# A change to a kernel

A Trainium2 kernel in raw Bass. Each change is traced through the code before it is run; then its result is given, and at the end why.

## The inputs

From the reference program:

~~~python
kernel_name = 'mk_lm_tower_d2_tok_ids512_r4_522131'
~~~

The reference program's inputs, by name, type and shape:

~~~text
x: int32 [64, 256]
L0_tok_weight: float32 [8000, 128]
L0_attn_Wqkv: float32 [384, 128]
L0_attn_temperature: float32 [8, 1, 1]
L0_attn_Wproj: float32 [128, 128]
L0_attn_bproj: float32 [128]
L0_ffn_W_router: float32 [128, 32]
L0_ffn_b_router: float32 [32]
L0_ffn_W_up: float32 [8, 128, 341]
L0_ffn_b_up: float32 [8, 341]
L0_ffn_W_down: float32 [32, 341, 128]
L0_ffn_b_down: float32 [32, 128]
L1_attn_Wq: float32 [128, 1024]
L1_attn_Wk: float32 [128, 1024]
L1_attn_Wv: float32 [128, 1024]
L1_attn_Wo: float32 [1024, 128]
L1_attn_bo: float32 [128]
L1_ffn_gate_w: float32 [128, 8]
L1_ffn_gate_b: float32 [8]
L1_ffn_w1: float32 [8, 128, 256]
L1_ffn_b1: float32 [8, 256]
L1_ffn_w2: float32 [8, 256, 128]
L1_ffn_b2: float32 [8, 128]
~~~

## The kernel

This version passes the check below. Parts that the changes do not touch are left out, as marked.

~~~python
from contextlib import ExitStack
import concourse.bass as bass
from concourse import mybir
F32 = mybir.dt.float32
F16 = mybir.dt.float16
F32R = mybir.dt.float32r
BF16 = mybir.dt.bfloat16
U32 = mybir.dt.uint32
U16 = mybir.dt.uint16
I32 = mybir.dt.int32
ALU = mybir.AluOpType
ACT = mybir.ActivationFunctionType
AX = mybir.AxisListType
P = 128
C = 128
NTOK = 64 * 256
NT = NTOK // P
TG = 4
# ... lines 19 to 25 left out
ROW = C + E0
# ... lines 27 to 30 left out
PORTS = ((0, 14), (14, 22), (22, 27), (27, 30), (30, 32))
NKA = 3
NK = len(PORTS)
XR, WR, YR = 11, 8, 4
REGS = [(g1 - g0) * TG * P + UT for g0, g1 in PORTS]
AREAS = [E1 * (r + UT) for r in REGS]
BASES = [sum(AREAS[:k]) for k in range(NK)]
NUNS = [2 * TG * (g1 - g0) + E1 for g0, g1 in PORTS]
# ... lines 39 to 45 left out
def portion(g):
    return [k for k, (g0, g1) in enumerate(PORTS) if g0 <= g < g1][0]
def place_steps():
    steps, at, ends, slot = [], {}, [], 0
    for k, (g0, g1) in enumerate(PORTS):
# ... lines 51 to 61 left out
    def __init__(self, eng, sem, base=0):
        self.eng, self.sem, self.base, self.n = eng, sem, base, 0
# ... lines 64 to 68 left out
def lm_tower(nc, x, L0_tok_weight, L0_attn_Wqkv, L0_attn_temperature, L0_attn_Wproj, L0_attn_bproj,
# ... lines 70 to 72 left out
    with ExitStack() as ctx:
        def sb(name, shape, dt=F32):
            return ctx.enter_context(nc.sbuf_tensor(name, shape, dt))
        def sem(name):
            return ctx.enter_context(nc.semaphore(name))
        bank = [ctx.enter_context(nc.psum_tensor(f"bank{n}", [P, 512], F32)) for n in range(8)]
        hbuf = nc.dram_tensor("hbuf", (NTOK, C), F32).ap()
        xrow = nc.dram_tensor("xrow", (NTOK, ROW), F32).ap()
# ... lines 81 to 134 left out
        xr = sb("xr", [P, 2, TG, ROW])
# ... lines 136 to 139 left out
        bproj3 = sb("bproj3", [P, TG * C], BF16)
        brout3 = sb("brout3", [P, TG * E0], BF16)
        pa = sb("pa", [P, NT, E0])
        kb = sb("kb", [P, NG * P])
        lanes = sb("lanes", [P, P])
        before = sb("before", [P, P])
        slot16 = sb("slot16", [P, CAP], F16)
        slotc = sb("slotc", [P, TG])
        junk = sb("junk", [P, NG * P], BF16)
        half16 = vo_place[:, 0:2].rearrange("p k n -> p (k n)").bitcast(U16)
        thr = sb("thr", [P, 1])
        thrh = sb("thrh", [P, 1])
        thrw = sb("thrw", [P, 2], U32)
        cand = sb("cand", [P, 2])
        keep = sb("keep", [P, 1])
        need = sb("need", [P, 1])
        cnt = sb("cnt", [P, 1])
        cnta = sb("cnta", [P, 1])
        lanesh = mtemp
        lanes16 = sb("lanes16", [P, P], BF16)
        candc = sb("candc", [P, 1])
        quota = sb("quota", [P, 1])
        diag = sb("diag", [E0, 2, E0])
        tq = sb("tq", [P, 2, E0])
        pc = sb("pc", [P, E0, P])
        xg_more = pc[:, 0:4 * TG].rearrange("p (q j) c -> p q j c", q=4)
        def xg_at(g):
            return xg[:, g % 8] if g % 8 < 4 else xg_more[:, g % 8 - 4]
        def probs_of(p):
            return xr[:, p, :, C:ROW]
        sel = sb("sel", [P, 2, P])
        cum = sb("cum", [P, 2, P])
        base = sb("base", [P, 2])
        edge = sb("edge", [P, 2])
        tab = sb("tab", [P, P + 1], F16)
        from0 = sb("from0", [P, CAP], F16)
        oneh = sb("oneh", [P, CAP], F16)
# ... lines 177 to 183 stand in the diff
        bupT = sb("bupT", [P, 3, 8])
        bupg = sb("bupg", [P, 3])
        wdn = sb("wdn", [P, 2, 3, C])
        ac = sb("ac", [P, 3, TG * P])
        gate = sb("gate", [P, 2, TG])
        ye = sb("ye", [P, 2, TG, C])
        identb = sb("identb", [P, P], BF16)
        causal = sb("causal", [P, 3 * P])
        wT = sb("wT", [P, 3, C])
        wqk = sb("wqk", [P, H1, C])
        wvo = sb("wvo", [P, H1, C])
        bo = sb("bo", [P, C])
        hx = sb("hx", [P, 2, 2, C])
        hb = sb("hb", [P, 2, 2, C])
        h3 = sb("h3", [P, 2, 2, C])
        st3 = sb("st3", [P, 2, 6])
        mv3 = sb("mv3", [P, 2, 2])
        r3 = sb("r3", [P, 3, 2])
        xn3 = sb("xn3", [P, 2, C])
        xT3 = sb("xT3", [P, 2, 2 * P])
        gT = sb("gT", [P, 2, 4 * P])
        vo = vo_place[:].rearrange("p (q j) n -> p q j n", q=2)
        nmax = sb("nmax", [P, 4, 2])
        rsum = sb("rsum", [P, 4, 2])
        rinv = sb("rinv", [P, 4, 2])
        pr_flat = pr_place[:].rearrange("p k n -> p (k n)")
        pr = pr_flat[:, 0:15 * P].rearrange("p (k n) -> p k n", k=5)
        prT = pr_flat[:, 15 * P:21 * P].rearrange("p (k n) -> p k n", k=2)
        w1s = pa[:, 0:64].rearrange("p j e -> p (j e)").rearrange("p (x f) -> p x f", x=E1)
        w2s = pa[:, 64:128].rearrange("p j e -> p (j e)").rearrange("p (x k m) -> p x (k m)", x=E1, k=2)
        gw = sb("gw", [P, E1])
        gb = sb("gb", [P, E1])
        b1n = sb("b1n", [E1, F1])
        b1T = sb("b1T", [P, E1, 2])
        which = sb("which", [P, E1])
        beforeb = sb("beforeb", [P, P], BF16)
        onesb = sb("onesb", [P, P], BF16)
# ... lines 221 to 241 left out
        padrow = sb("padrow", [P, XW])
        ends = sb("ends", [1, NK, E1], U32)
        ui = sb("ui", [P, NK], I32)
        uf = sb("uf", [P, NK])
        row0f = sb("row0f", [P, NK, E1])
        nun = sb("nun", [P, E1])
        nuni = sb("nuni", [P, E1], U32)
        cun = sb("cun", [P, E1])
        past = sb("past", [P, E1])
        ux = sb("ux", [P, 1])
        ur = sb("ur", [P, 1])
        unit_x = sb("unit_x", [P, NK], U32)
        unit_r = sb("unit_r", [P, NK], U32)
        pcf = pc[:].rearrange("p e t -> p (e t)")
        b2s = pcf[:, 3072:4096].rearrange("p (x c) -> p x c", x=E1)
        xu = kb[:, 2592:2592 + XR * XW].rearrange("p (u c) -> p u c", u=XR)
        wu = pa[:].rearrange("p j e -> p (j e)")[:, 0:6 * WB].rearrange("p (u c) -> p u c", u=6)
        wu_more = sb("wu_more", [P, 2, WB])
        xTu = pcf[:, 0:256].rearrange("p (u t) -> p u t", u=2)
        hTu = pcf[:, 256:1024].rearrange("p (u k t) -> p u k t", u=3, k=2)
        yw = pcf[:, 1024:1280].rearrange("p (u c) -> p u c", u=2)
        yu = pcf[:, 1280:1792].rearrange("p (u c) -> p u c", u=YR)
        vof = vo_place[:].rearrange("p k n -> p (k n)")
        xu_end = pr_place[:].rearrange("p k n -> p (k n)")[:, 0:ER * XW].rearrange("p (u c) -> p u c", u=ER)
        wu_end = vof[:, 0:4 * WB].rearrange("p (u c) -> p u c", u=4)
        def xu_at(t):
            return xu[:, t % XR] if t < RING else xu_end[:, (t - RING) % ER]
        def wu_at(t):
            q = t % WR if t < RING else (t - RING) % ER
            return wu[:, q] if q < 6 else wu_more[:, q - 6] if q < WR else wu_end[:, q - WR]
        zx = junk[:].bitcast(F32).rearrange("p (q j c) -> p q j c", q=2, j=TG)
        h3x = pcf[:, 2048:3072].rearrange("p (q j c) -> p q j c", q=2, j=TG)
        res = pcf[:, 3072:4096].rearrange("p (q j c) -> p q j c", q=2, j=TG)
        with ExitStack() as early:
            def sbe(name, shape):
                return early.enter_context(nc.sbuf_tensor(name, shape, F32))
            wqn = sbe("wqn", [P, H1 * C])
# ... lines 279 to 287 stand in the diff
        prep_c = sem("prep_c")
        ids_ready = sem("ids_ready")
        idst_ready = sem("idst_ready")
        gathered = [[sem(f"gathered{w}{p}") for p in range(2)] for w in range(2)]
        root_ready = sem("root_ready")
        bias_step = sem("bias_step")
        xn_ready = sem("xn_ready")
        xT_mm = sem("xT_mm")
        xT_ready = sem("xT_ready")
        kv_mm = sem("kv_mm")
        kv_ready = sem("kv_ready")
        q_mm = sem("q_mm")
        q_ready = sem("q_ready")
        kvs_mm = sem("kvs_mm")
        md_ready = sem("md_ready")
        o_mm = sem("o_mm")
        o_ready = sem("o_ready")
        oT_mm = sem("oT_mm")
        oT_ready = sem("oT_ready")
        y_mm = sem("y_mm")
        h1_ready = sem("h1_ready")
        x2_ready = sem("x2_ready")
        x2T_mm = sem("x2T_mm")
        x2T_ready = sem("x2T_ready")
        lg_mm = sem("lg_mm")
        lg_sub = sem("lg_sub")
        lg_exp = sem("lg_exp")
        p_ready = sem("p_ready")
        pa_ready = sem("pa_ready")
        pT_mm = sem("pT_mm")
        pT_ready = sem("pT_ready")
        stored = [sem(f"stored{p}") for p in range(2)]
        stored_x = [sem(f"stored_x{p}") for p in range(2)]
        dve_step = sem("dve_step")
        lanes_s = sem("lanes_s")
        pcT_mm = sem("pcT_mm")
        pc_ready = sem("pc_ready")
# ... lines 325 to 327 left out
        cnt_act_ready = sem("cnt_act_ready")
        cand_ready = sem("cand_ready")
        cnt_mm = sem("cnt_mm")
        find_step = sem("find_step")
        diag_ready = sem("diag_ready")
        tq_mm = sem("tq_mm")
        tq_ready = sem("tq_ready")
        cum_ready = sem("cum_ready")
        base_mm = sem("base_mm")
        sel_step = sem("sel_step")
        oneh_ready = sem("oneh_ready")
        tab_mm = sem("tab_mm")
        idx_ready = sem("idx_ready")
        xe_in = [sem(f"xe_in{p}") for p in range(2)]
        xeT_mm = sem("xeT_mm")
        xeT_ready = sem("xeT_ready")
        wup_in = [sem(f"wup_in{p}") for p in range(2)]
        wdn_in = [sem(f"wdn_in{p}") for p in range(2)]
        up_mm = sem("up_mm")
        ac_ready = sem("ac_ready")
        dn_mm = sem("dn_mm")
        ye_ready = sem("ye_ready")
        added = [sem(f"added{p}") for p in range(2)]
        w_c = sem("w_c")
        masks_begun = sem("masks_begun")
        mask_set = sem("mask_set")
        wT_mm = sem("wT_mm")
        wT_ready = sem("wT_ready")
        fold_mm = sem("fold_mm")
        fold_ready = sem("fold_ready")
        h2_in = [sem(f"h2_in{p}") for p in range(2)]
        hb_ready = sem("hb_ready")
        prep_step = sem("prep_step")
        xn3_ready = sem("xn3_ready")
        xT3_mm = sem("xT3_mm")
        xT3_ready = sem("xT3_ready")
        part_ready = sem("part_ready")
# ... lines 365 to 370 stand in the diff
        max_ready = sem("max_ready")
        exp_ready = sem("exp_ready")
        rinv_ready = sem("rinv_ready")
        pr_ready = sem("pr_ready")
        prT_mm = sem("prT_mm")
        prT_ready = sem("prT_ready")
        head_mm = sem("head_mm")
        h3_ready = sem("h3_ready")
        h3_out = [sem(f"h3_out{p}") for p in range(2)]
        NB = NTOK // (2 * P)
        GBANK, VBANK, SBANK, TBANK, OBANK = 0, 2, (3, 4), 5, 1
        S_LAG, N_LAG, T_LAG, O_LAG = 1, 2, 4, 5
# ... lines 383 to 388 stand in the diff
        xn4_ready = sem("xn4_ready")
        xT4_mm = sem("xT4_mm")
        xT4_ready = sem("xT4_ready")
        gate_mm = sem("gate_mm")
        lg4_ready = sem("lg4_ready")
        gap_ready = sem("gap_ready")
        gap_exp = sem("gap_exp")
        mask_ready = sem("mask_ready")
        rank_mm = sem("rank_mm")
        rank_read = sem("rank_read")
        twice = sem("twice")
        pos_ready = sem("pos_ready")
        spread = sem("spread")
        padded = sem("padded")
        table_step = sem("table_step")
        table_ready = sem("table_ready")
        xu_in = [sem(f"xu_in{q}") for q in range(WR)]
        end_in = xu_in + [sem(f"end_in{q}") for q in range(WR, ER)]
        def end_there(j):
            q = j % ER
            return 32 * (j // ER + 1 + (len(range(q, RING, WR)) if q < WR else 0))
        xy_mm = sem("xy_mm")
        xTu_ready = sem("xTu_ready")
        bundled = sem("bundled")
        yw_ready = sem("yw_ready")
        upu_mm = sem("upu_mm")
        hTu_ready = sem("hTu_ready")
        yu_ready = sem("yu_ready")
        z_out = [sem(f"z_out{q}") for q in range(YR)]
        z_in = [sem(f"z_in{p}") for p in range(2)]
        res_step = sem("res_step")
        res_ready = sem("res_ready")
        out_done = [sem(f"out_done{p}") for p in range(2)]
        BIAS_STEPS = 20
        NU = E0 // 4
        NP = NG // 2
        def portion_of(t):
            return [k for k in range(NK) if UNIT0[k] <= t < UNIT0[k + 1]][0]
# ... lines 427 to 429 left out
        U = NB * H1
# ... lines 431 to 434 left out
        for t, u in SLOT_OF.items():
            early = u - 4 if t < RING + WR else max(u - 4 - min(3, (t - RING - WR + 2) // 2), (PORTS[portion_of(t)][1] + 1) * 2 * H1 + H1 + 1)
# ... lines 437 to 457 left out
        for k, (g0, g1) in enumerate(PORTS[:-1]):
# ... lines 459 to 461 left out
        assert list(RESULT_AT.values()) == list(range(PORTS[-1][0]))
# ... lines 463 to 474 left out
        def _(sp):
# ... lines 476 to 549 left out
            def pad_regions(k):
                g1 = PORTS[k][1]
# ... lines 552 to 584 left out
            def turn_result(c):
# ... lines 586 to 588 left out
                if c < NG:
                    k = portion(c)
                    if c == PORTS[k][0]:
                        for q in range(YR):
                            sp.wait_ge(z_out[q], given(UNIT0[k + 1], q))
                        for q in range(2):
                            sp.wait_ge(h3_out[q], 16 * PORTS[k][1])
# ... lines 596 to 603 left out
            for u in range(NI * 2 * H1):
# ... lines 605 to 608 left out
                if h == 1 and n + 2 < NB:
# ... lines 610 to 612 left out
                if h == O_LAG and 1 <= n <= NB:
# ... lines 614 to 616 left out
                for k in range(NK):
                    if (i, p, h) == (PORTS[k][1] + 1, 1, 4 if k < NK - 1 else 0):
# ... lines 619 to 623 left out
            for c in range(PORTS[NK - 1][0], NG + 2):
# ... lines 625 to 628 left out
        def _(pool):
# ... lines 630 to 712 left out
            def take(e, q):
# ... lines 714 to 716 left out
                for c in range(TG):
                    pool.indirect_dma_start(out=xe[:, p, c], out_offset=None, in_=xrow,
# ... lines 719 to 780 left out
            for u in range(NI * 2 * H1):
                n, h = u // H1, u % H1
                i, p = n // 2, n % 2
                if h == 0 and n < NB:
# ... lines 785 to 800 left out
        def _(act):
            act.wait_ge(consts, 7)
            act.wait_ge(prep_t, 5)
            act.activation(ids[:], bank[0][:, 0:P], ACT.Copy).then_inc(ids_ready, 1)
            act.activation(wqkvT[:], bank[1][:, 0:3 * C], ACT.Copy).then_inc(prep_c, 1)
            act.activation(wprojT[:], bank[2][:, 0:C], ACT.Copy).then_inc(prep_c, 1)
            act.wait_ge(prep_t, 7)
            act.activation(headc[:], bank[3][:, 0:H0], ACT.Copy).then_inc(prep_c, 1)
            act.activation(mtemp[:], bank[4][:, 0:P], ACT.Copy).then_inc(prep_c, 1)
# ... lines 810 to 821 left out
            def second_turned(g, p):
                act.wait_ge(x2T_mm, g + 1)
                act.activation(x2T[:, p], bank[4 * p + 3][:, :], ACT.Copy).then_inc(x2T_ready, 1)
# ... lines 825 to 827 left out
            def probs_turned(g, p):
                act.wait_ge(pT_mm, g + 1)
                act.activation(kb[:, bass.ds(g * P, P)], bank[4 * p + 3][:, 0:P], ACT.Copy).then_inc(pT_ready, 1)
            def one(v, w):
                i = 2 * v + w
                g0, r0 = 2 * i, 2 * (i - 1)
                for p in range(2):
                    act.wait_ge(xT_mm, g0 + p + 1)
                    act.activation(xT[:, p], bank[4 * p][:, :], ACT.Copy).then_inc(xT_ready, 1)
                for p in range(2):
                    for m in range(2):
# ... lines 839 to 841 left out
                        act.activation(vv[:, p, 2 * m:2 * m + 2, 0:C], b2[:, :, C:2 * C], ACT.Copy).then_inc(kv_ready, 1)
# ... lines 843 to 857 left out
                for p in range(2):
                    act.wait_ge(oT_mm, g0 + p + 1)
                    act.activation(oT[:, p], bank[4 * p + 1][:, :], ACT.Copy).then_inc(oT_ready, 1)
# ... lines 861 to 875 left out
            for k in range(0, 8, 2):
                act.wait_ge(pcT_mm, k + 1)
                act.activation(pc[:, 4 * k:4 * k + 4], bank[k][:, :].rearrange("p (e t) -> p e t", e=4), ACT.Copy).then_inc(pc_ready, 1)
            act.wait_ge(bup_mm, 1)
            act.activation(bupT[:, 0:2], bank[1][:, 0:16].rearrange("p (k u) -> p k u", k=2), ACT.Copy).then_inc(bup_ready, 1)
            act.activation(bupT[0:FCH[2], 2], bank[1][0:FCH[2], 16:24], ACT.Copy).then_inc(bup_ready, 1)
            words = kb[:].bitcast(U16)
            act.wait_ge(pT_ready, NG)
            act.activation(half16[:, HALF:2 * HALF], words[:, 2 * HALF + 1::2], ACT.Copy).then_inc(cnt_act_ready, 1)
            act.wait_ge(cnt_act_ready, 1)
            for b in range(COUNTS - 1):
# ... lines 887 to 890 left out
                if h < H1 and part == 1:
                    act.wait_ge(wT_mm, h + 1)
                    act.activation(wT[:], bank[2][:, 0:3 * C].rearrange("p (k c) -> p k c", k=3), ACT.Copy).then_inc(wT_ready, 1)
                if 1 <= h <= H1 and part == 0:
                    act.wait_ge(fold_mm, h)
                    act.activation(wqk[:, h - 1], bank[3][:, 0:C], ACT.Copy, scale=float(C) ** -0.5).then_inc(fold_ready, 1)
                    act.activation(wvo[:, h - 1], bank[3][:, C:2 * C], ACT.Copy).then_inc(fold_ready, 1)
                if b == 3 * H1 + 1:
                    act.wait_ge(bup_mm, 2)
                    act.activation(b1T[:].rearrange("p x k -> p k x"), bank[2][:, 0:2 * E1].rearrange("p (k x) -> p k x", k=2), ACT.Copy).then_inc(b1_ready, 1)
            act.wait_ge(bup_ready, 2)
            act.wait_ge(consts, 17)
            def rows_turned(e):
                act.wait_ge(xeT_mm, e + 1)
                act.activation(xeT[:], bank[0][:, :], ACT.Copy).then_inc(xeT_ready, 1)
            def hidden(v, last):
                if not first(v):
                    act.wait_ge(ac_ready, 12 * v)
                act.activation(bupg[:, 0:2], bupT[:, 0:2, bass.ds(v, 1)].rearrange("p k a -> p (k a)"), ACT.Copy).then_inc(bup_ready, 1)
                act.activation(bupg[0:FCH[2], 2:3], bupT[0:FCH[2], 2, bass.ds(v, 1)], ACT.Copy).then_inc(bup_ready, 1)
# ... lines 911 to 924 left out
            def turned(n, p):
                act.wait_ge(xT3_mm, n + 1)
                act.activation(xT3[:, p], bank[VBANK][:, 0:2 * P], ACT.Copy)
                act.activation(x_part[0][:, p], bank[VBANK][:, 0:2 * P], ACT.Copy).then_inc(xT3_ready, 1)
            def exps(u, h):
# ... lines 930 to 932 left out
                s2 = bank[SBANK[h % 2]]
                act.activation(pr[:, u % PRN, 0:P], s2[:, 0:P], ACT.Exp, bias=nmax[:, h % 4, 0:1],
                               accum_out=rsum[:, h % 4, 0:1])
                act.activation(pr[:, u % PRN, P:3 * P], s2[:, P:3 * P], ACT.Exp, bias=nmax[:, h % 4, 1:2],
                               accum_out=rsum[:, h % 4, 1:2]).then_inc(exp_ready, 1)
                if u + 2 < NB * H1:
                    set_mask(u + 2)
            def set_mask(u):
                if u >= 2:
                    act.wait_ge(exp_ready, u - 1)
                act.activation(bank[SBANK[u % 2]][:, 0:3 * P], causal[:], ACT.Copy).then_inc(mask_set, 1)
            act.wait_ge(fold_ready, 2 * H1)
            act.activation(wqk_part[0][:], wqk[:], ACT.Copy).then_inc(part_ready, 1)
            act.activation(wvo_part[0][:], wvo[:], ACT.Copy).then_inc(part_ready, 1)
# ... lines 947 to 950 left out
            def gates_turned(g):
                act.wait_ge(xT4_mm, g + 1)
                act.activation(xT4, bank[GBANK][:, :], ACT.Copy).then_inc(xT4_ready, 1)
# ... lines 954 to 956 left out
            def unit_step(c):
                x, up, down = STEPS[c]
                act.wait_ge(xy_mm, c + 1)
                if x is not None:
                    act.activation(xTu[:, x % 2], xy_bank(c)[:, 0:P], ACT.Copy).then_inc(xTu_ready, 1)
                if down is not None:
                    if down >= 2:
                        act.wait_ge(yu_ready, down - 1)
                    act.activation(yw[:, down % 2], xy_bank(c)[:, P:2 * P], ACT.Copy, scale=xu_at(down)[:, C:C + 1])\
                        .then_inc(yw_ready, 1)
                if up is not None:
                    act.wait_ge(upu_mm, up + 1)
                    for k in range(2):
                        ins = act.activation(hTu[:, up % 3, k], up_bank(c)[:, k * P:(k + 1) * P], ACT.Relu,
                                             bias=wu_at(up)[:, F1 + 2 * C + k:F1 + 2 * C + k + 1])
                    ins.then_inc(hTu_ready, 1)
            def load_weights(t):
                q = t - RING
                k = portion_of(t)
                j = t - UNIT0[k]
                act.wait_ge(yu_ready, t - (WR if q < WR else ER) + 1)
                e = act.value_load(unit_x[j:j + 1, k:k + 1], min_val=0, max_val=E1 - 1)
                act.dma_start(wu_at(t), bundle[bass.ds(e, 1)].rearrange("a p c -> (a p) c")).then_inc(end_in[q % ER], 16)
            def heads(i):
                for p in range(2):
                    n = 2 * i + p
                    for h in range(H1):
                        u = H1 * n + h
                        if u - 1 in STEP_AT:
                            unit_step(STEP_AT[u - 1])
                        for t in LOADS.get(u, ()):
                            if t >= RING and (t - RING) % 2:
                                if t - RING < WR:
                                    act.wait_ge(head_mm, U)
                                act.wait_ge(table_ready, portion_of(t) + 1)
                                load_weights(t)
                        if (p, h) == (1, 1) and gated(i - 1):
# ... lines 994 to 1000 stand in the diff
                                .then_inc(vo_ready, 1)
                        if h == 5 and n + 1 < NB:
                            turned(n + 1, 1 - p)
                        if there(u - S_LAG):
                            exps(u - S_LAG, (h - S_LAG) % H1)
                        if (p, h) == (1, 5) and gated(i - 1):
                            gaps(i - 1)
            for i in range(NI):
                heads(i)
        @block.vector
        def _(dve):
            dve.wait_ge(w_in, 16 * 7)
            dve.tensor_copy(idrowf[:], idrow[:]).then_inc(prep_c, 1)
            dve.wait_ge(consts, 7)
            dve.tensor_scalar(headt[:], head[:], temp[:, 0:1], None, ALU.mult).then_inc(prep_c, 1)
            def stats(src, a, steps):
                for j in range(TG):
                    steps.done(dve.bn_stats(st[:, a, j], src[:, j]))
                steps.wait()
                dve.nop(nofuse=True)
                for j in range(TG):
                    ins = dve.bn_aggr(mv[:, a, j], st[:, a, j])
                steps.done(ins)
            def three_parts(row, out, width):
                low = lg[:, 0].rearrange("p j e -> p (j e)")[:, 0:width]
                part = lg[:, 1].rearrange("p j e -> p (j e)")[:, 0:width]
                cut = junk[:, 0:width]
                src = row[:]
                for k in range(3):
                    bias.done(dve.tensor_copy(cut, src))
                    bias.wait()
                    if k == 0:
                        bias.done(dve.tensor_scalar(part, cut, ident[:, 0:1], None, ALU.mult))
                    else:
                        bias.done(dve.scalar_tensor_tensor(out=part, in0=cut, scalar=ident[:, k:k + 1], in1=part, op0=ALU.mult, op1=ALU.add))
                    bias.done(dve.tensor_tensor(low, src, cut, ALU.subtract))
                    bias.wait()
# ... lines 1038 to 1077 left out
            def router_max(g, p, steps):
# ... lines 1079 to 1082 left out
                dve.tensor_tensor(lg[:, p], sums, mx[:, p].unsqueeze(2).to_broadcast([P, TG, E0]), ALU.subtract)\
# ... lines 1084 to 1185 left out
            def settle(b, bit, k0):
                for k, (c0, c1) in enumerate(PIECES):
                    dve.tensor_scalar(junk[:, c0:c1], half16[:, c0:c1], keep[:, 0:1], cand[:, k0 % 2:k0 % 2 + 1], ALU.subtract, ALU.is_ge)\
# ... lines 1189 to 1275 left out
            def gates(e, p, n, guard):
# ... lines 1277 to 1279 left out
                n.done(dve.tensor_copy(gate[:, p], xe[:, p, :, bass.ds(C + e, 1)].rearrange("p c a -> p (c a)")))
# ... lines 1281 to 1329 left out
            def prep_norm(n, p):
# ... lines 1331 to 1333 left out
                for j in range(2):
                    ins = dve.tensor_scalar(xn3[:, j], hx[:, p, j], mv3[:, j, 0:1], r3[:, 0, j:j + 1], ALU.subtract, ALU.mult)
                ins.then_inc(xn3_ready, 1)
            def maxima(u, h):
                dve.wait_ge(s_mm, u + 1)
                s2 = bank[SBANK[h % 2]]
                dve.tensor_reduce(nmax[:, h % 4, 0:1], s2[:, 0:P], AX.X, ALU.max, negate=True)
                dve.tensor_reduce(nmax[:, h % 4, 1:2], s2[:, P:3 * P], AX.X, ALU.max, negate=True).then_inc(max_ready, 1)
# ... lines 1342 to 1373 left out
            def gate_norm(g):
# ... lines 1375 to 1378 left out
                for j in range(TG):
                    ins = dve.tensor_scalar(xr4s[g % 2][:, 0, j, 0:C], hh[:, j], mv4[:, j, 0:1], r4[:, 0, j:j + 1], ALU.subtract, ALU.mult)
                ins.then_inc(xn4_ready, 1)
            def gate_logits(g):
                dve.wait_ge(gate_mm, g + 1)
                dve.tensor_tensor(lg4[:], bank[GBANK][:, 0:TG * E1].rearrange("p (j x) -> p j x", j=TG),
                                  gb[:].unsqueeze(1).to_broadcast([P, TG, E1]), ALU.add).then_inc(lg4_ready, 1)
            def gate_top(g):
# ... lines 1387 to 1397 left out
                dve.tensor_tensor(gap[:], top[:, :, 1], top[:, :, 0], ALU.subtract).then_inc(gap_ready, 1)
# ... lines 1399 to 1440 left out
            for k, (w, part) in enumerate(((wqk, wqk_part), (wvo, wvo_part))):
                dve.wait_ge(part_ready, k + 1)
                dve.tensor_tensor(part[1][:], w[:], part[0][:].bitcast(F32), ALU.subtract).then_inc(parts_split, 1)
            def split(n, p):
                dve.wait_ge(xT3_ready, n + 1)
                dve.tensor_tensor(x_part[1][:, p], xT3[:, p], x_part[0][:, p].bitcast(F32), ALU.subtract).then_inc(parts_split, 1)
# ... lines 1447 to 1459 left out
            def table(k, r):
# ... lines 1461 to 1463 left out
                if r == 0:
                    n_.done(dve.tensor_copy(ends[0:1, k], nextrow[0:1, k]))
                    n_.done(dve.tensor_tensor(nun[:], nextrow[:, k], row0f[:, k], ALU.subtract))
# ... lines 1467 to 1497 left out
                p = c % 2
                dve.wait_ge(res_ready, c)
                dve.wait_ge(z_in[p], 32 * (c // 2 + 1))
                if c >= 2:
                    dve.wait_ge(out_done[p], 16 * (c // 2))
                dve.tensor_tensor(res[:, p], zx[:, p, :, 0:C], zx[:, p, :, C:2 * C], ALU.add).then_inc(res_step, 1)
                dve.wait_ge(res_step, c + 1)
                dve.tensor_tensor(res[:, p], res[:, p], h3x[:, p], ALU.add).then_inc(res_ready, 1)
            def slots(i):
                for p in range(2):
                    n = 2 * i + p
                    for h in range(H1):
                        u = H1 * n + h
                        if h in (1, 2, 3) and n + 1 < NB:
                            root = [prep_root, 5 * (h - 1), 1, 1]
                        elif p == 0 and h in (6, 7) and gated(i - 1):
                            root = [gate_root, 7 * (h - 6), 1, 2]
                        else:
                            root = [None, 0, 0, 0]
                        def root_step(root=root):
                            for _ in range(root[2]):
                                root[0](root[1])
                                root[1] += 1
                            root[2], root[3] = root[3], root[2]
                        if (p, h) == (1, 7) and gated(i - 1):
                            gate_place(i - 1)
                        if (p, h) == (1, 3) and gated(i - 1):
                            gate_logits(i - 1)
                        root_step()
                        if there(u - N_LAG):
                            inverses(u - N_LAG, (h - N_LAG) % H1)
                        if there(u - S_LAG):
                            maxima(u - S_LAG, (h - S_LAG) % H1)
                        root_step()
                        if there(u - N_LAG):
                            norm_first(u - N_LAG, (h - N_LAG) % H1)
                        root_step()
# ... lines 1535 to 1540 stand in the diff
                        if h == 0 and n + 1 < NB:
                            prep_stats(n + 1, 1 - p, i + p)
                        if h == 3 and n + 1 < NB:
                            prep_norm(n + 1, 1 - p)
                        if h == 6 and n + 1 < NB:
                            split(n + 1, 1 - p)
                        if h == O_LAG - 1 and there(u - O_LAG):
                            finish(n - 1, 1 - p, i, p)
                        if (p, h) in GATE_SLOTS and gated(i - 1):
                            GATE_SLOTS[p, h](i - 1)
                        if u - 1 in STEP_AT:
                            unit_out(STEP_AT[u - 1])
                        for k in range(NK):
                            if i == PORTS[k][1] + 1 and p == 0 and h < TABLE_PARTS:
                                table(k, h)
                        if u - LATE in RESULT_AT and u - LATE >= U:
                            results(RESULT_AT[u - LATE])
            split(0, 0)
            GATE_SLOTS = {(0, 5): gate_stats, (0, 7): gate_norm, (1, 4): gate_top,
                          (1, 5): gate_mask, (1, 6): gate_weights}
            for i in range(NI):
                slots(i)
            for c in range(PORTS[NK - 1][0], NG):
                results(c)
        @block.tensor
        def _(pe):
            pe.wait_ge(consts, 7)
            pe.wait_ge(w_in, 16 * 7)
            pe.wait_ge(prep_c, 2)
            pe.transpose(bank[0][:, 0:P], idrowf[:], ident[:]).then_inc(prep_t, 1)
            for k in range(3):
                pe.transpose(bank[1][:, k * P:(k + 1) * P], wqkv_n[:, k], ident[:]).then_inc(prep_t, 1)
            pe.transpose(bank[2][:, 0:P], wproj_n[:], ident[:]).then_inc(prep_t, 1)
            pe.transpose(bank[3][:, 0:H0], head[:], ident[0:H0, 0:H0]).then_inc(prep_t, 1)
            pe.matmul(bank[4][:, 0:P], headt[:], head[:], start=True, stop=True).then_inc(prep_t, 1)
            pe.wait_ge(prep_c, 6)
            pe.wait_ge(bias_step, BIAS_STEPS)
# ... lines 1578 to 1585 left out
            def logits(g, p):
                pe.wait_ge(x2T_ready, g + 1)
                pe.matmul(bank[4 * p + 3][:, 0:TG * E0], onesb[:], brout3[:], start=True, stop=False, skip_group_check=True)
                for j in range(TG):
                    ins = pe.matmul(bank[4 * p + 3][:, j * E0:(j + 1) * E0], x2T[:, p, j * P:(j + 1) * P], wrout[:],
                                    start=False, stop=True, skip_group_check=True)
# ... lines 1592 to 1595 left out
            def one(v, w):
# ... lines 1597 to 1637 left out
                for p in range(2):
# ... lines 1639 to 1642 left out
                    pe.matmul(bank[4 * p + 2][:, :], onesb[:], bproj3[:], start=True, stop=False, skip_group_check=True)
# ... lines 1644 to 1646 left out
                for p in range(2):
                    pe.wait_ge(oT_ready, g0 + p + 1)
                    for j in range(TG):
                        ins = pe.matmul(bank[4 * p + 2][:, j * P:(j + 1) * P], oT[:, p, j * P:(j + 1) * P], wprojT[:],
                                        start=False, stop=True, skip_group_check=True)
# ... lines 1652 to 1674 left out
            def count(b):
                pieces = LAST_PIECES if b == COUNTS - 1 else PIECES
                for k, (c0, c1) in enumerate(pieces):
                    pe.wait_ge(cnt_ready, len(PIECES) * b + k + 1)
                    for c in range(c0, c1, P):
                        ins = pe.matmul(bank[0][:, 0:P], lanes16[:], junk[:, c:c + P], start=(c == 0), stop=(c + P == pieces[-1][1]),
                                        skip_group_check=True)
                if b < COUNTS - 1:
                    pe.wait_ge(cnt_act_ready, b + 2)
                    ins = pe.matmul(bank[0][:, 0:1], lanesh[:], cnta[:, 0:1], start=False, stop=True, skip_group_check=True)
# ... lines 1685 to 1688 left out
            for b in range(COUNTS):
# ... lines 1690 to 1695 left out
                if h < H1 and part == 0:
                    if h > 0:
                        pe.wait_ge(wT_ready, h)
                    for k, w in enumerate((wqn, wkn, wvn)):
# ... lines 1700 to 1730 left out
            def turn_rows(e, p, guard):
                pe.wait_ge(xe_in[p], guard)
                for c in range(TG):
                    ins = pe.transpose(bank[0][:, c * P:(c + 1) * P], xe[:, p, c, 0:C], ident[:])
# ... lines 1735 to 1739 left out
                    if not (last and q >= 2):
                        rows(e + 2)
                    pe.wait_ge(xeT_ready, e + 1)
                    pe.wait_ge(wup_in[p], 16 * (2 * v + q // 2 + 1))
                    for k in range(3):
                        pe.matmul(bank[1 + k][0:FCH[k], :], wup[:, p, k * P:k * P + FCH[k]], xeT[:], start=True, stop=True)\
                            .then_inc(up_mm, 1)
                    if not (last and q >= 1):
                        bases(e + 3)
                    if not (last and q == 3):
                        turn_rows(e + 1, 1 - p, 64 * (2 * v + (q + 1) // 2 + 1))
                    pe.wait_ge(ac_ready, 3 * e + 3)
                    pe.wait_ge(wdn_in[p], 48 * (2 * v + q // 2 + 1))
                    if not (first(v) and q == 0):
                        pe.wait_ge(ye_ready, e)
                    for c in range(TG):
                        for k in range(3):
                            m = FCH[k] + (k == 2)
                            ins = pe.matmul(bank[4][:, c * P:(c + 1) * P], ac[0:m, k, c * P:(c + 1) * P], wdn[0:m, p, k],
                                            start=(k == 0), stop=(k == 2))
                    ins.then_inc(dn_mm, 1)
            serve(0, False)
            for v in range(1, NU - 1):
                serve(v, False)
            serve(NU - 1, True)
            pe.wait_ge(fold_ready, 2 * H1)
            pe.wait_ge(ye_ready, E0)
            pe.wait_ge(idx_ready, E0)
            pe.wait_ge(consts4, 14 + 3 * NK)
            PARTS = ((1, 0), (0, 1), (0, 0))
            def turned(n):
                pe.wait_ge(xn3_ready, n + 1)
                if not first(n):
                    pe.wait_ge(vo_ready, 4 * n)
                for j in range(2):
                    ins = pe.transpose(bank[VBANK][:, j * P:(j + 1) * P], xn3[:, j], ident[:])
                ins.then_inc(xT3_mm, 1)
            def scores(u, h, p, n):
                s2 = bank[SBANK[h % 2]]
                g = gT[:, h // 2 % 2, (h % 2) * 2 * P:(h % 2 + 1) * 2 * P]
# ... lines 1780 to 1785 stand in the diff
                pe.wait_ge(pr_ready, u + 1)
                if u >= 1:
                    pe.wait_ge(prT_ready, u)
                for k in range(3):
                    ins = pe.transpose(bank[TBANK][:, k * P:(k + 1) * P], pr[:, u % PRN, k * P:(k + 1) * P], ident[:])
                ins.then_inc(prT_mm, 1)
            def sums(u, h, p, n):
                o = bank[OBANK]
                pe.wait_ge(prT_ready, u + 1)
                if h == 0:
                    pe.wait_ge(vo_ready, 4 * n + 4)
                    if n >= 1:
                        pe.wait_ge(h3_ready, n)
                v0, v1 = (vo[:, p, j, h * C:(h + 1) * C] for j in range(2))
                pe.matmul(o[:, 0:P], prT[:, h % 2, 0:P], v0, start=(h == 0), stop=False, skip_group_check=True)
                pe.matmul(o[:, P:2 * P], prT[:, h % 2, P:2 * P], v0, start=False, stop=False, skip_group_check=True)
                pe.matmul(o[:, P:2 * P], prT[:, h % 2, 2 * P:3 * P], v1, start=False, stop=(h == H1 - 1),
                          skip_group_check=True).then_inc(head_mm, 1)
            def unit_step(c):
                x, up, down = STEPS[c]
                if upto(free_at(c), 0):
                    pe.wait_ge(xTu_ready, upto(free_at(c), 0))
                if upto(free_at(c), 2):
                    pe.wait_ge(yw_ready, upto(free_at(c), 2))
                if x is not None:
                    if x < RING:
                        pe.wait_ge(xu_in[x % WR], 32 * (x // WR + 1))
                    else:
                        pe.wait_ge(end_in[(x - RING) % ER], end_there(x - RING))
                    ins = pe.transpose(xy_bank(c)[:, 0:P], xu_at(x)[:, 0:C], ident[:])
                if down is not None:
                    pe.wait_ge(hTu_ready, down + 1)
                    for k in range(2):
                        ins = pe.matmul(xy_bank(c)[:, P:2 * P], hTu[:, down % 3, k], wu_at(down)[:, F1 + k * C:F1 + (k + 1) * C],
                                        start=(k == 0), stop=(k == 1))
                ins.then_inc(xy_mm, 1)
                if up is not None:
                    pe.wait_ge(xTu_ready, up + 1)
                    if upto(free_at(c), 1):
                        pe.wait_ge(hTu_ready, upto(free_at(c), 1))
                    for k in range(2):
                        ins = pe.matmul(up_bank(c)[:, k * P:(k + 1) * P], wu_at(up)[:, k * P:(k + 1) * P], xTu[:, up % 2],
                                        start=True, stop=True)
                    ins.then_inc(upu_mm, 1)
            def slots(i):
                for p in range(2):
                    n = 2 * i + p
                    for h in range(H1):
                        u = H1 * n + h
                        if h == 0 and n < NB:
# ... lines 1836 to 1844 stand in the diff
                                pe.wait_ge(xT4_ready, i)
                            if (p, h) == (1, 4) and gated(i - 1):
                                pe.wait_ge(lg4_ready, i)
                            for k in range(2):
                                for m, (a, b) in enumerate(PARTS):
                                    ins = pe.matmul(bank[GBANK][:, k * 2 * P:(k + 1) * 2 * P], wqk_part[a][:, h + k], x_part[b][:, p],
                                                    start=(m == 0), stop=(m == 2))
                            ins.then_inc(g_mm, 1)
                        if h == 5 and n + 1 < NB:
                            turned(n + 1)
                        if there(u - S_LAG):
                            scores(u - S_LAG, (h - S_LAG) % H1, p if h >= S_LAG else 1 - p, n if h >= S_LAG else n - 1)
                        if h < 4 and n < NB:
                            if h == 0 and p == 0 and gated(i - 2):
                                pe.wait_ge(rank_read, i - 1)
                            if h > 0:
                                pe.wait_ge(vo_ready, 4 * n + h)
                            for m, (a, b) in enumerate(PARTS):
                                ins = pe.matmul(bank[VBANK][:, :], x_part[b][:, p, (h % 2) * P:(h % 2 + 1) * P],
                                                wvo_part[a][:, 4 * (h // 2):4 * (h // 2) + 4], start=(m == 0), stop=(m == 2))
                            ins.then_inc(vo_mm, 1)
                        if there(u - T_LAG):
                            turns(u - T_LAG, (h - T_LAG) % H1)
                        if there(u - O_LAG):
                            sums(u - O_LAG, (h - O_LAG) % H1, p if h >= O_LAG else 1 - p, n if h >= O_LAG else n - 1)
                        if (p, h) == (1, 6) and gated(i - 1):
                            if n + 1 < NB:
                                pe.wait_ge(xT3_ready, n + 2)
                            if n >= NB:
                                pe.wait_ge(vo_ready, 4 * NB)
                                pe.wait_ge(rank_read, i - 1)
                            gate_ranks(i - 1)
                        if u == U + H1:
                            pe.wait_ge(prT_ready, U)
                            pe.wait_ge(h3_ready, NB)
                        if u in STEP_AT:
                            unit_step(STEP_AT[u])
            def gate_turn(g):
                pe.wait_ge(xn4_ready, g + 1)
                for j in range(TG):
                    ins = pe.transpose(bank[GBANK][:, j * P:(j + 1) * P], xr4s[g % 2][:, 0, j, 0:C], ident[:])
                ins.then_inc(xT4_mm, 1)
            def gate_products(g):
                pe.wait_ge(xT4_ready, g + 1)
                for j in range(TG):
                    ins = pe.matmul(bank[GBANK][:, j * E1:(j + 1) * E1], xT4[:, j * P:(j + 1) * P], gw[:], start=True, stop=True)
# ... lines 1891 to 1924 left out
~~~

## The check

Each version is built for the chip and then run in the instruction-level simulator with its race detector on. The run must end, and the outputs must be finite and agree with the reference within bounds. A version can fail by a data race, a semaphore race, a deadlock, NaN or inf, wrong values, a read of memory that it has not written, or a refusal by the build. The simulator fills memory that was never written with NaN and refuses most reads of bytes that still belong to an earlier tile. The race detector takes semaphore waits and drains, with what follows from them, as order. Queue order serves between TensorE's matmuls and transposes, except in the row-tile case below; on another engine it does not order a compute instruction's write after an earlier compute instruction's read, whatever the distance. It also counts as data races, when nothing orders them, two engines on one PSUM bank and 32-partition quadrant, reads included; two matmuls from different row tiles of one tiling mode into one bank and quadrant; and two Pool instructions in which different Q7 cores both read or both write the same 16 partitions, the cores being counted from each operand's start partition. A wait on an engine's compute instruction covers its earlier compute instructions. Most reads of SBUF or PSUM bytes last written under another tensor's name are refused, padding included.

## Change 1, to the kernel above

~~~diff
--- before.py
+++ after.py
@@ -177,7 +177,6 @@
         tbase = sb("tbase", [P, TG])
         cnt4 = sb("cnt4", [P, TG])
         idx = sb("idx", [P, 4, TG], U32)
-        xe = sb("xe", [P, 2, TG, ROW])
         xeT = sb("xeT", [P, TG * P])
         wup = sb("wup", [P, 2, FF])
         bup_n = sb("bup_n", [8, FF])
@@ -279,9 +278,11 @@
             wkn = sbe("wkn", [P, H1 * C])
             wvn = sbe("wvn", [P, H1 * C])
             won = sbe("won", [P, H1, C])
+            xe = sbe("xe", [P, 2, TG, ROW])
         wqk_part = [sb(f"wqk_part{k}", [P, H1, C], F32R) for k in range(2)]
         wvo_part = [sb(f"wvo_part{k}", [P, H1, C], F32R) for k in range(2)]
         x_part = [sb(f"x_part{k}", [P, 2, 2 * P], F32R) for k in range(2)]
+        g_part = sb("g_part", [P, 2, 2, 2, P], F32R)
         w_in = sem("w_in")
         consts = sem("consts")
         prep_t = sem("prep_t")
@@ -365,6 +366,7 @@
         parts_split = sem("parts_split")
         g_mm = sem("g_mm")
         g_ready = sem("g_ready")
+        g_low = sem("g_low")
         vo_mm = sem("vo_mm")
         vo_ready = sem("vo_ready")
         s_mm = sem("s_mm")
@@ -383,6 +385,10 @@
         PRN = 5
         def there(u, count=NB * H1):
             return not isinstance(u, int) or 0 <= u < count
+        SPLIT_FROM = PORTS[0][1] * 2 + 4
+        def late_half(h):
+            v = bank[GBANK][:, :].rearrange("p (k q) -> p k q", k=2)[:, :, P:2 * P]
+            return v, g_part[:, h // 2 % 2]
         consts4 = sem("consts4")
         b1_ready = sem("b1_ready")
         d_step = sem("d_step")
@@ -994,7 +1000,13 @@
                             gates_turned(i - 1)
                         if h % 2 == 0 and n < NB:
                             act.wait_ge(g_mm, 4 * n + h // 2 + 1)
-                            act.activation(gT[:, h // 2 % 2], bank[GBANK][:, :], ACT.Copy).then_inc(g_ready, 1)
+                            if n < SPLIT_FROM:
+                                act.activation(gT[:, h // 2 % 2], bank[GBANK][:, :], ACT.Copy).then_inc(g_ready, 1)
+                            else:
+                                late, parts = late_half(h)
+                                act.activation(parts[:, 0], late, ACT.Copy)
+                                act.activation(gT[:, h // 2 % 2].rearrange("p (k q) -> p k q", k=2)[:, :, 0:P],
+                                               bank[GBANK][:, :].rearrange("p (k q) -> p k q", k=2)[:, :, 0:P], ACT.Copy).then_inc(g_ready, 1)
                         if h < 4 and n < NB:
                             act.wait_ge(vo_mm, 4 * n + h + 1)
                             act.activation(vo[:, p, h % 2, (h // 2) * 512:(h // 2 + 1) * 512], bank[VBANK][:, :], ACT.Copy)\
@@ -1535,6 +1547,10 @@
                         if there(u - N_LAG):
                             norm_rest(u - N_LAG, (h - N_LAG) % H1)
                         root_step()
+                        if h % 2 == 0 and SPLIT_FROM <= n < NB:
+                            late, parts = late_half(h)
+                            dve.wait_ge(g_ready, 4 * n + h // 2 + 1)
+                            dve.tensor_tensor(parts[:, 1], late, parts[:, 0].bitcast(F32), ALU.subtract).then_inc(g_low, 1)
                         if there(u - T_LAG):
                             turn(u - T_LAG, (h - T_LAG) % H1)
                         root_step()
@@ -1780,6 +1796,13 @@
                 pe.wait_ge(g_ready, 4 * n + h // 2 + 1)
                 pe.wait_ge(mask_set, u + 1)
                 pe.matmul(s2[:, 0:P], g[:, 0:P], xT3[:, p, 0:P], start=False, stop=True, skip_group_check=True)
+                if n >= SPLIT_FROM:
+                    pe.wait_ge(g_low, 4 * (n - SPLIT_FROM) + h // 2 + 1)
+                    for m, (a, b) in enumerate(PARTS):
+                        ins = pe.matmul(s2[:, P:3 * P], g_part[:, h // 2 % 2, b, h % 2], x_part[a][:, p], start=False, stop=(m == 2),
+                                        skip_group_check=True)
+                    ins.then_inc(s_mm, 1)
+                    return
                 pe.matmul(s2[:, P:3 * P], g[:, P:2 * P], xT3[:, p], start=False, stop=True, skip_group_check=True)\
                     .then_inc(s_mm, 1)
             def turns(u, h):
@@ -1836,9 +1859,13 @@
                             pe.wait_ge(parts_split, n + 3)
                         if (p, h) == (1, 1) and gated(i - 1):
                             pe.wait_ge(g_ready, min(4 * n + 1, 4 * NB))
+                            if n >= SPLIT_FROM:
+                                pe.wait_ge(g_low, min(4 * (n - SPLIT_FROM) + 1, 4 * (NB - SPLIT_FROM)))
                             gate_turn(i - 1)
                         if (p, h) == (1, 3) and gated(i - 1):
                             pe.wait_ge(g_ready, min(4 * n + 2, 4 * NB))
+                            if n >= SPLIT_FROM:
+                                pe.wait_ge(g_low, min(4 * (n - SPLIT_FROM) + 2, 4 * (NB - SPLIT_FROM)))
                             gate_products(i - 1)
                         if h % 2 == 0 and n < NB:
                             if (p, h) == (1, 2) and gated(i - 1):
~~~

### Trace

1. Hunks in order.
 - `xe` leaves the long-lived `sb` list and reappears as `sbe("xe", ...)` at the end of the `early` stack.
 - `g_part` [P,2,2,2,P] F32R is added after `x_part`.
 - Semaphore `g_low` is added.
 - `SPLIT_FROM` and `late_half` (GBANK columns P:2P of each head) are added.
 - ACT: for n >= SPLIT_FROM, the single GBANK copy becomes two copies, into `parts[:, 0]` and the first halves of `gT`.
 - DVE: a subtract from GBANK into `parts[:, 1]`, raising `g_low`.
 - PE `scores`: the second product becomes three F32R matmuls behind `g_low`.
 - PE slots: `g_low` waits are added before `gate_turn` and `gate_products`.

2. Constants. `SPLIT_FROM` = 14*2+4 = 32 and `NB` = 16384/256 = 64. `pc` and its 4096-wide view `pcf` give E0 = 32, so ROW = 160. `vo` and four pairs per n give H1 = 8. `xe` is 2*4*160*4 = 5120 B per partition. `wqn`, `wkn`, `wvn` and `won` are 4096 B each, 16384 B together.

3. Space. Before, `xe` took 5120 B beside the later list of 8192+8192+4096 = 20480 B, 25600 B in all. After, the early list is 21504 B and the later list is 20480+4096 = 24576 B; the larger counts. The total falls by 1024 B at that point, so space is not lost.

4. New overlap. Counted from the start of the early region, `xe` lies at 16384..21504. `x_part` lies at 16384..20480 and `g_part` at 20480..24576. Can `x_part` be written while `xe` is still in use?
 - First writer: ACT `turned(0)`, which waits `xT3_mm` 1.
 - PE issues that transpose only after `serve(NU - 1, True)` and `pe.wait_ge(ye_ready, E0)`.
 - PE's own reads of `xe` (`turn_rows`) come earlier in PE, and `xT3_mm` covers them.
 - The gather DMAs are covered by `pe.wait_ge(xe_in[p], guard)`.
 - DVE's `gate[:, p]` copy feeds the result that `ye_ready` signals. PE also waits `xn3_ready`, from DVE.
 - `x_part[1]` is written by DVE's `split`, after `xT3_ready`.
 The chain orders each printed use.

5. Names on those bytes. Could `x_part` or `g_part` be read while bytes still carry the name `xe`? For each p, `turned` fills all of `x_part[0][:, p]` and `split` all of `x_part[1][:, p]`, before PE passes `pe.wait_ge(parts_split, n + 3)`. For `g_part`, ACT fills [P,2,128] of `parts[:, 0]` and DVE all of `parts[:, 1]`. The matmuls read those bytes after `g_low`. No byte is read under a foreign name. Some definitions that might alias `xe` are left out; nothing printed does.

6. Shapes. `late` is [P,2,128], stride 256 floats, in bank 0. `parts[:, 0]` is [P,2,128]. The `gT` slice, rearranged with k=2 and cut to 0:P, is [P,2,128], as is its source. In `scores`, `g_part[:, h // 2 % 2, b, h % 2]` is [P,128] and `x_part[a][:, p]` is [P,256], giving 256 columns in s2, within one bank. DVE has one PSUM input and one SBUF input; the output is F32R, as in `split`. Both matmul operands are F32R. Legal.

7. Values. `late` for k = h%2 is the query block that `g[:, P:2 * P]` held. PARTS gives x low by g high, x high by g low, and high by high: the usual three-term product. With start=False all three add onto the mask, as the replaced matmul did. `gT`'s second half goes unwritten from n = 32, but `return` skips its only printed reader. Values should hold near fp32.

8. Does PE overwrite GBANK before DVE reads it? At (32, h=2), PE has already issued `scores` for head 0 in slot 1, behind `g_low` >= 1. At (33, h=0), slot 7 issued head 6 of n = 32, behind `g_low` >= 4. At a middle trip, (40, h=4), head 2 in slot 3 waited 4*8+2 = 34, which is pair 1. Each g write thus follows the previous pair's subtract.

9. The gate uses come ahead of `scores` in their slot, so the step 8 argument does not reach them. At n = 33 slot 1, `gate_turn` waits `g_low` >= 5: four pairs of n = 32 plus pair 0. Slot 3 waits 6. At n = 65 the min gives 128 = 4*32, the full total. The added waits close these two places.

10. ACT against DVE on bank 0. DVE waits `g_ready` at 4*n + h//2 + 1, raised by the second ACT copy, so both copies are over. ACT's next touch of bank 0 is the next g copy or `gates_turned`, each behind a PE increment that follows a `g_low` wait. `xT4_mm` at (1,2) is one such. No conflict.

11. Reuse of `g_part`, two buffers. At pair j, ACT waits `g_mm` for j. PE issued that after both scores of pair j-2 and the first of j-1. For j at h = 4 of n = 32, heads 0, 1 and 2 have gone. DVE's reads of j-2 were awaited by PE through `g_low`. DVE's write follows `g_ready` of j, so it inherits that order.

12. Longer life of `x_part`. Head 7 of n-1 reads `x_part[:, 1-p]` in slot 0 of n. The overwrite for n+1 is ACT `turned` at slot 5, behind PE's transposes in slot 5, which are later on PE; `split` at slot 6 follows ACT. Ordered.

13. Deadlock. DVE slot u now needs ACT's g copy of slot u. Before that, DVE's `maxima(u-1)` already needs PE slot u past the g matmul. For even h, `scores(u-1)` is odd head h-1, whose pair DVE finished in slot u-2. PE slot u+1 needs DVE slot u's subtract, which precedes `turn` and waits on nothing from PE slot u+1. Ahead of its copy, ACT may run `unit_step`, whose `yu_ready` >= down-1 refers to older steps. `load_weights` on ACT serves t >= RING, whose first ones wait `head_mm` U, so they fall after the split has ended. No cycle is visible.

14. `g_low` has one incrementer, DVE, and waits rise monotonically to 128. The change takes one more semaphore; the exact count cannot be formed.

15. Weighing. No fault was found in the printed lines. The riskiest new access is DVE's late read of bank 0 against PE's next write. It is closed by `pe.wait_ge(g_low, 4 * (n - SPLIT_FROM) + h // 2 + 1)` in `scores`, with the two gate waits. The `xe` overlap is next, closed by PE's `ye_ready`, `xn3_ready` and ACT's `xT3_mm`. The residual risk lies in unseen uses of `xe` and in the numerical bounds. The forecast is a pass.

Verdict before the run: it passes the check (chance of passing: 86 in 100).

### Result

The version passed the check. It also gave the right result on a Trainium2 chip.

## Why change 1 passed

A near version failed with a data race:

~~~text
PsumBankConflict: PSUM bank conflict (core 0): DVE READ(bank0) and the earlier Activation READ(bank0) both use PSUM bank 0, partitions 0-31, and nothing orders them: the earlier instruction is Activation instruction #1911 and engine DVE is only synchronized with Activation instructions through #1910.
Prior Instruction I-18446 : ACT Activation out=[dt.float32@gT_set:[[1024, 128], [256, 2], [1, 128]]] in=[dt.float32@bank0_set:[[512, 128], [256, 2], [1, 128]], 0, 1, 0] func=ActivationFunctionType.Copy  update:S[g_early]++1
[cut]
~~~

From that version to this one (the hunks that bear on the fault; 4 others are left out):

~~~diff
--- before.py
+++ after.py
@@ -1006,7 +1005,7 @@
                             else:
                                 late, parts = late_half(h)
-                                act.activation(parts[:, 0], late, ACT.Copy).then_inc(g_ready, 1)
+                                act.activation(parts[:, 0], late, ACT.Copy)
                                 act.activation(gT[:, h // 2 % 2].rearrange("p (k q) -> p k q", k=2)[:, :, 0:P],
-                                               bank[GBANK][:, :].rearrange("p (k q) -> p k q", k=2)[:, :, 0:P], ACT.Copy).then_inc(g_early, 1)
+                                               bank[GBANK][:, :].rearrange("p (k q) -> p k q", k=2)[:, :, 0:P], ACT.Copy).then_inc(g_ready, 1)
                         if h < 4 and n < NB:
                             act.wait_ge(vo_mm, 4 * n + h + 1)
~~~

The easiest place to break is PSUM bank 0 (`bank[GBANK]`) between two readers. ACT reads it twice per pair, for `parts[:, 0]` and for the first halves of `gT`, while DVE reads it in `dve.tensor_tensor(parts[:, 1], late, ...)`. DVE's columns differ from those of ACT's `gT` copy, but that does not help. The check's rule and the Trainium skill's PSUM page both go by bank and 32-partition quadrant, reads against reads included.

What keeps it right is the placement of `.then_inc(g_ready, 1)` on the second ACT copy. DVE's `dve.wait_ge(g_ready, 4 * n + h // 2 + 1)` then covers that copy and, since a wait on an engine's compute instruction covers its earlier compute instructions, the first too.

In the near version `g_ready` stood on the first copy and the second raised `g_early`, which DVE's wait did not cover. The message names exactly this pair: the prior instruction is the `gT` copy with `update:S[g_early]++1`, Activation #1911, and DVE was synchronized only through #1910.

In the other direction, PE overwrites bank 0 only after waiting on `g_low`: in `scores` before the next g product, and separately before `gate_turn` and `gate_products`. The near version was not run on a chip; the PSUM page measures ScalarE and VectorE reads of one bank and quadrant as a collision.

The trace in hindsight. The forecast was right. Step 10 decided it: `g_ready` is "raised by the second ACT copy, so both copies are over", the very order the near version lacked. Steps 8 and 9 close PE's overwrites; their values 34, 5, 6 and 128 recount correctly, as do 25600 and 24576 bytes in step 3. Step 10 is wrong in one detail: it puts `xT4_mm` at (1,2), but `gate_turn`, which raises it, and ACT's `gates_turned` both stand under `(p, h) == (1, 1)`; (1,2) is where PE waits on `xT4_ready`. The order it argues still holds. In step 13 the contents of `LOADS` are left out, so that part rests partly on unseen lines. Step 15 ranks PE's next write above the ACT and DVE reads, where the near version in fact broke. The pass settles the open doubts about unseen uses of `xe` and about the numerical bounds.

To carry over. When one PSUM copy is split in two and another engine then reads the same bank, check that the semaphore it waits on is raised by the last copy, even if the reads touch different columns.
